# A deeper norm pipeline in the K/Q rotary phase, and a different queue and semaphore for the first ternary weight stripe

A Trainium2 kernel in raw Bass for eight cores, reviewed for correctness before it was run.

## The reference

~~~python
import numpy as np
import jax
import jax.numpy as jnp
def _softmax(x, axis=-1):
    return jax.nn.softmax(x, axis=axis)
def _gelu(x):
    return jax.nn.gelu(x, approximate=True)
def _silu(x):
    return jax.nn.silu(x)
def _sigmoid(x):
    return jax.nn.sigmoid(x)
def _layernorm(x, axis=-1, eps=1e-5):
    m = jnp.mean(x, axis=axis, keepdims=True)
    v = jnp.var(x, axis=axis, keepdims=True)
    return (x - m) / jnp.sqrt(v + eps)
def _scatter_add(tgt, idx, src, axis=0):
    return tgt.at[idx].add(src)
def _segment_sum(src, seg, n):
    return jax.ops.segment_sum(src, seg, n)
kernel_name = 'mk_seq_preln_d1_jaxref_2048_b43df5'
def setup_inputs(seed: int = 0):
    np.random.seed(seed)
    _w = jnp.asarray
    def _L0_attn_setup():
        import jax, jax.numpy as jnp
        import numpy as np
        D_MODEL = 2048
        NUM_HEADS = 16
        D_HEAD = D_MODEL // NUM_HEADS
        ROPE_THETA = 10000.0
        MAX_SEQ_LEN = 2048
        NEG_INF = -1e+30
        def _rope_tables(seq_len):
            pos = jnp.arange(seq_len, dtype=jnp.float32)[:, None]
            i = jnp.arange(0, D_HEAD, 2, dtype=jnp.float32)
            freqs = 1.0 / ROPE_THETA ** (i / D_HEAD)
            angles = pos * freqs
            return (jnp.cos(angles), jnp.sin(angles))
        def _apply_rope(x, cos, sin):
            x1 = x[..., 0::2]
            x2 = x[..., 1::2]
            r1 = x1 * cos - x2 * sin
            r2 = x1 * sin + x2 * cos
            return jnp.stack([r1, r2], axis=-1).reshape(x.shape)
        key = jax.random.key(seed)
        ks = jax.random.split(key, 5)
        b, s = (2, 2048)
        scale = 1.0 / np.sqrt(D_MODEL)
        return {'x': jax.random.normal(ks[0], (b, s, D_MODEL), jnp.float32), 'Wq': jax.random.normal(ks[1], (D_MODEL, D_MODEL), jnp.float32) * scale, 'bq': jnp.zeros((D_MODEL,), jnp.float32), 'Wk': jax.random.normal(ks[2], (D_MODEL, D_MODEL), jnp.float32) * scale, 'bk': jnp.zeros((D_MODEL,), jnp.float32), 'Wv': jax.random.normal(ks[3], (D_MODEL, D_MODEL), jnp.float32) * scale, 'bv': jnp.zeros((D_MODEL,), jnp.float32), 'Wo': jax.random.normal(ks[4], (D_MODEL, D_MODEL), jnp.float32) * scale, 'bo': jnp.zeros((D_MODEL,), jnp.float32)}
    _L0_attn_in = _L0_attn_setup()
    def _L0_ffn_setup():
        import jax, jax.numpy as jnp
        import numpy as np
        EPS = 1e-05
        def _weight_quant(w):
            scale = jnp.clip(jnp.mean(jnp.abs(w)), EPS, None)
            wq = jnp.clip(jnp.round(w / scale), -1.0, 1.0) * scale
            return w + jax.lax.stop_gradient(wq - w)
        def _act_quant(x):
            scale = 127.0 / jnp.clip(jnp.max(jnp.abs(x), axis=-1, keepdims=True), EPS, None)
            xq = jnp.clip(jnp.round(x * scale), -128.0, 127.0) / scale
            return x + jax.lax.stop_gradient(xq - x)
        def _bitlinear(x, w):
            return jnp.einsum('...i,oi->...o', _act_quant(x), _weight_quant(w))
        key = jax.random.key(seed)
        k1, k2, k3, k4 = jax.random.split(key, 4)
        d_model, d_ffn = (2048, 8192)
        B, S = (4, 2048)
        x = jax.random.normal(k1, (B, S, d_model), dtype=jnp.float32)
        w_gate = jax.random.normal(k2, (d_ffn, d_model), dtype=jnp.float32) * d_model ** (-0.5)
        w_up = jax.random.normal(k3, (d_ffn, d_model), dtype=jnp.float32) * d_model ** (-0.5)
        w_down = jax.random.normal(k4, (d_model, d_ffn), dtype=jnp.float32) * d_ffn ** (-0.5)
        return {'x': x, 'w_gate': w_gate, 'w_up': w_up, 'w_down': w_down}
    _L0_ffn_in = _L0_ffn_setup()
    _d = {
        "L0_attn_x": _L0_attn_in["x"],
        "L0_attn_Wq": _L0_attn_in["Wq"],
        "L0_attn_bq": _L0_attn_in["bq"],
        "L0_attn_Wk": _L0_attn_in["Wk"],
        "L0_attn_bk": _L0_attn_in["bk"],
        "L0_attn_Wv": _L0_attn_in["Wv"],
        "L0_attn_bv": _L0_attn_in["bv"],
        "L0_attn_Wo": _L0_attn_in["Wo"],
        "L0_attn_bo": _L0_attn_in["bo"],
        "L0_ffn_w_gate": _L0_ffn_in["w_gate"],
        "L0_ffn_w_up": _L0_ffn_in["w_up"],
        "L0_ffn_w_down": _L0_ffn_in["w_down"],
    }
    _x0 = _d["L0_attn_x"]
    _d["L0_attn_x"] = jax.random.normal(jax.random.fold_in(jax.random.key(seed), 1), (4, 4096, 2048), dtype=_x0.dtype)
    del _x0
    return _d
def reference(L0_attn_x, L0_attn_Wq, L0_attn_bq, L0_attn_Wk, L0_attn_bk, L0_attn_Wv, L0_attn_bv, L0_attn_Wo, L0_attn_bo, L0_ffn_w_gate, L0_ffn_w_up, L0_ffn_w_down):
    def _L0_attn_ref(x, Wq, bq, Wk, bk, Wv, bv, Wo, bo):
        import jax, jax.numpy as jnp
        import numpy as np
        D_MODEL = 2048
        NUM_HEADS = 16
        D_HEAD = D_MODEL // NUM_HEADS
        ROPE_THETA = 10000.0
        MAX_SEQ_LEN = 2048
        NEG_INF = -1e+30
        def _rope_tables(seq_len):
            pos = jnp.arange(seq_len, dtype=jnp.float32)[:, None]
            i = jnp.arange(0, D_HEAD, 2, dtype=jnp.float32)
            freqs = 1.0 / ROPE_THETA ** (i / D_HEAD)
            angles = pos * freqs
            return (jnp.cos(angles), jnp.sin(angles))
        def _apply_rope(x, cos, sin):
            x1 = x[..., 0::2]
            x2 = x[..., 1::2]
            r1 = x1 * cos - x2 * sin
            r2 = x1 * sin + x2 * cos
            return jnp.stack([r1, r2], axis=-1).reshape(x.shape)
        b, s, _ = x.shape
        q = x @ Wq.T + bq
        k = x @ Wk.T + bk
        v = x @ Wv.T + bv
        def split(t):
            return t.reshape(b, s, NUM_HEADS, D_HEAD).transpose(0, 2, 1, 3)
        q, k, v = (split(q), split(k), split(v))
        cos, sin = _rope_tables(s)
        q = _apply_rope(q, cos, sin)
        k = _apply_rope(k, cos, sin)
        scores = jnp.einsum('bhqd,bhkd->bhqk', q, k) / jnp.sqrt(jnp.float32(D_HEAD))
        causal = jnp.tril(jnp.ones((s, s), dtype=bool))
        scores = jnp.where(causal[None, None], scores, NEG_INF)
        attn = jax.nn.softmax(scores, axis=-1)
        out = jnp.einsum('bhqk,bhkd->bhqd', attn, v)
        out = out.transpose(0, 2, 1, 3).reshape(b, s, D_MODEL)
        return out @ Wo.T + bo
    def _L0_ffn_ref(x, w_gate, w_up, w_down):
        import jax, jax.numpy as jnp
        import numpy as np
        EPS = 1e-05
        def _weight_quant(w):
            scale = jnp.clip(jnp.mean(jnp.abs(w)), EPS, None)
            wq = jnp.clip(jnp.round(w / scale), -1.0, 1.0) * scale
            return w + jax.lax.stop_gradient(wq - w)
        def _act_quant(x):
            scale = 127.0 / jnp.clip(jnp.max(jnp.abs(x), axis=-1, keepdims=True), EPS, None)
            xq = jnp.clip(jnp.round(x * scale), -128.0, 127.0) / scale
            return x + jax.lax.stop_gradient(xq - x)
        def _bitlinear(x, w):
            return jnp.einsum('...i,oi->...o', _act_quant(x), _weight_quant(w))
        gate = _bitlinear(x, w_gate)
        up = _bitlinear(x, w_up)
        return _bitlinear(jax.nn.silu(gate) * up, w_down)
    x = L0_attn_x
    x = x + _L0_attn_ref(_layernorm(x, axis=-1), L0_attn_Wq, L0_attn_bq, L0_attn_Wk, L0_attn_bk, L0_attn_Wv, L0_attn_bv, L0_attn_Wo, L0_attn_bo)
    x = x + _L0_ffn_ref(_layernorm(x, axis=-1), L0_ffn_w_gate, L0_ffn_w_up, L0_ffn_w_down)
    return x
~~~

## The kernel before

This version passed the check below.

Parts that the change does not touch are left out, as marked.

~~~python
import numpy as np
from contextlib import ExitStack
import concourse.bass as bass
import concourse.mybir as mybir
from concourse.bass_utils import run_bass_kernel_spmd
F32 = mybir.dt.float32
BF16 = mybir.dt.bfloat16
FP8 = mybir.dt.float8e4
I32 = mybir.dt.int32
AF = mybir.ActivationFunctionType
ALU = mybir.AluOpType
AX = mybir.AxisListType
D = 2048
S = 4096
NH = 16
DH = 128
DF = 8192
OWN = 2048
NIC = D // 128
NW_OWN = OWN // 512
NW_KV = S // 512
NKB = S // 128
TWO_PI = 2.0 * np.pi
CH = float(np.round(TWO_PI * 2 ** 11) * 2.0 ** -11)
CM = float(np.round((TWO_PI - CH) * 2 ** 25) * 2.0 ** -25)
CL = float(np.round((TWO_PI - CH - CM) * 2 ** 39) * 2.0 ** -39)
CR = float(np.float32(TWO_PI - CH - CM - CL))
IH = float(np.float32(1.0 / TWO_PI))
IL = float(np.float32(1.0 / TWO_PI - IH))
PH = float(np.float32(np.pi / 2))
PM2 = float(np.float32(np.pi / 2 - PH))
PL2 = float(np.float32(np.pi / 2 - PH - PM2))
PIM = float(np.nextafter(np.float32(np.pi), np.float32(0.0)))
MAGIC = float(3 * 2 ** 51)
RND = float(3 * 2 ** 22)
SCALE = float(np.float32(1.0 / np.sqrt(128.0)))
class _RInst:
# ... lines 38 to 40 left out
    def then_inc(self, sem, val=1):
        self.incs.append((sem, val))
        return self
class Rec:
    FUSE = ("tensor_tensor", "tensor_scalar", "scalar_tensor_tensor", "tensor_copy",
# ... lines 46 to 50 left out
    def _op(self, meth, *a, **k):
        inst = _RInst()
        self.ops.append((meth, a, k, inst))
        return inst
    def __getattr__(self, meth):
# ... lines 56 to 86 left out
def build_program(upto=99):
    nc = bass.Bass("TRN2", target_bir_lowering=False)
    d_xkv = nc.dram_tensor("xkv", [S, D], F32, kind="ExternalInput")
    d_WqT = nc.dram_tensor("WqT", [D, D], F32, kind="ExternalInput")
    d_WkT = nc.dram_tensor("WkT", [D, D], F32, kind="ExternalInput")
    d_WvT = nc.dram_tensor("WvT", [D, D], F32, kind="ExternalInput")
    d_WoT = nc.dram_tensor("WoT", [D, D], F32, kind="ExternalInput")
    d_bqT = nc.dram_tensor("bqT", [128, NH], F32, kind="ExternalInput")
    d_bkT = nc.dram_tensor("bkT", [128, NH], F32, kind="ExternalInput")
    d_bqS = nc.dram_tensor("bqS", [128, NH], F32, kind="ExternalInput")
    d_bkS = nc.dram_tensor("bkS", [128, NH], F32, kind="ExternalInput")
    d_bvb = nc.dram_tensor("bvb", [128, D], F32, kind="ExternalInput")
    d_bob = nc.dram_tensor("bob", [128, D], F32, kind="ExternalInput")
    d_wgT = nc.dram_tensor("wgT", [D, DF], F32, kind="ExternalInput")
    d_wuT = nc.dram_tensor("wuT", [D, DF], F32, kind="ExternalInput")
    d_wdT = nc.dram_tensor("wdT", [DF, D], F32, kind="ExternalInput")
    d_qpos = nc.dram_tensor("qpos", [1, OWN], F32, kind="ExternalInput")
    d_pos = nc.dram_tensor("pos", [1, NKB + 128], F32, kind="ExternalInput")
    d_kpos = nc.dram_tensor("kpos", [128, NKB], F32, kind="ExternalInput")
    d_jcol = nc.dram_tensor("jcol", [128, 1], F32, kind="ExternalInput")
    d_sgn = nc.dram_tensor("sgn", [128, 1], F32, kind="ExternalInput")
    d_ident = nc.dram_tensor("ident", [128, 128], F32, kind="ExternalInput")
    d_out = nc.dram_tensor("out", [OWN, D], F32, kind="ExternalOutput")
    d_xlnkv = nc.dram_tensor("xlnkv", [S, D], BF16)
    d_qT = nc.dram_tensor("qTd", [D, OWN], BF16)
    d_kT = nc.dram_tensor("kTd", [D, S], BF16)
    d_v = nc.dram_tensor("vd", [NH, 128, NKB, 128], BF16)
    d_x1 = nc.dram_tensor("x1d", [OWN, D], F32)
    d_xint = nc.dram_tensor("xintd", [OWN, D], BF16)
    d_h = nc.dram_tensor("hd", [NW_OWN, DF // 512, 128, 2048], F32)
    d_w0 = nc.dram_tensor("w0d", [16, 128, 1024], FP8)
    d_wdt = nc.dram_tensor("wdtd", [4, 8, 128, 4096], FP8)
    Y = Rec("sync")
    T = Rec("tensor")
    V = Rec("vector")
    Sc = Rec("scalar")
    G = Rec("gpsimd")
    RECS = [Y, T, V, Sc, G]
    st = ExitStack()
    sems = []
    def mksem(name):
        s = Sem(st.enter_context(nc.semaphore(name)), name)
        sems.append(s)
        return s
    sT = mksem("sT")
# ... lines 132 to 134 left out
    dm = {n: mksem("d_" + n) for n in
          ["misc", "x0", "x1", "xt0", "xt1", "w0", "st0", "st1", "q0", "q1",
           "kv0", "kv1", "c0", "c1", "h0", "h1", "o0", "o1", "p0", "p1",
           "g0", "g1", "u0", "u1", "dd0", "dd1", "wr0", "wr1", "wr2", "tn0",
           "tn1", "wa0", "wa1", "wb0", "wb1", "gx0", "gx1", "gs0", "gs1", "gi",
           "W0", "W1", "W2", "xl0", "xl1", "xl2", "ls0", "ls1", "bv", "bv1", "bv2", "kv2", "kv3", "tw", "ts", "wg0", "wg1", "wg2", "wg3", "l0", "l1", "l2", "hs0", "hs1", "hs2", "wd0", "wd1", "wd2", "wd3",
# ... lines 141 to 150 left out
    sb = lambda name, shape, dt: st.enter_context(nc.sbuf_tensor(name, shape, dt))
# ... lines 152 to 163 left out
    sbA = lambda name, shape, dt: pA.enter_context(nc.sbuf_tensor(name, shape, dt))
# ... lines 165 to 170 left out
    sb01 = lambda name, shape, dt: p01.enter_context(nc.sbuf_tensor(name, shape, dt))
    g_sel = sb01("g_sel", [128, 143], BF16)
    g_nB = sb01("g_nB", [128, 4], F32)
    g_Bd = sb01("g_Bd", [128, NH], F32)
# ... lines 175 to 183 left out
    big = [st.enter_context(nc.psum_tensor(f"big{i}", [128, 1024], F32)) for i in range(2)]
    pb = [big[i // 2][:, (i % 2) * 512:(i % 2 + 1) * 512] for i in range(4)]
    pb += [st.enter_context(nc.psum_tensor(f"pb{i}", [128, 512], F32))[:] for i in (4, 5)]
# ... lines 187 to 193 left out
    def gop(meth, *a, **k):
        wait(G, (sG, sG.v))
        return sG.inc(getattr(G, meth)(*a, **k))
    def top(meth, *a, **k):
        return sT.inc(getattr(T, meth)(*a, **k))
    gop("memset", g_ones_row[:], 1.0)
    gop("memset", g_ones_col[:], 1.0)
    gop("memset", g_onesb[:], 1.0)
    gop("memset", g_sel[:], 0.0)
    gop("memset", g_sel[:, 15:16], 1.0)
    gop("memset", g_Bd[:], 0.0)
    gop("memset", g_c10k[:], 10000.0)
# ... lines 206 to 223 left out
    def load_head(n):
        if n >= len(heads):
            return
        t, h = heads[n]
# ... lines 228 to 236 left out
        W = 1024 * (t + 1)
# ... lines 238 to 243 left out
    with ExitStack() as p1:
        sb1 = lambda name, shape, dt: p1.enter_context(nc.sbuf_tensor(name, shape, dt))
        banks = pb + [p1.enter_context(nc.psum_tensor(f"p1b{i}", [128, 512], F32))[:]
# ... lines 247 to 251 left out
        bvt = sb1("p1_bv", [128, 512], F32)
        vo = [sb1(f"p1_vo{i}", [128, 512], BF16)[:] for i in range(2)]
        vo += [bvt[:, i * 256:(i + 1) * 256].bitcast(BF16) for i in range(2)]
        lnS = sb1("p1_lnS", [128, 3 * 32], F32)
        wcol = sb1("p1_wcol", [128, 64], F32)
        wtot = g_wtot
        wat = [R1[:, 4096 + i * 1024:5120 + i * 1024] for i in range(2)]
        posr = W0f[0:1, 1792:1952]
        qposr = vo[0][0:1, 0:256].bitcast(F32)
        xsem = [dm["xl0"], dm["xl1"], dm["xl2"]]
        x7 = xT[7][:].bitcast(F32)
        xb = [R1[:, 0:2048], R1[:, 2048:4096], x7[:, 0:2048]]
        lnb = [R1[:, 4096:5120].bitcast(BF16), x7[:, 2048:3072].bitcast(BF16)]
        NEARLY = 28
# ... lines 266 to 290 left out
        KQ = [(k, g) for k in ("k", "q") for g in range(8)]
        WV = [W0f, W1f, W2f, W1f]
        WSRC = {"v": d_WvT, "k": d_WkT, "q": d_WqT}
# ... lines 294 to 316 left out
        wait(T, (sV, sV.v), memtok)
        top("matmul", banks[7][:, 0:1], g_ones_row[:], g_c127[:], start=True, stop=True)
        wait(T, misctok)
        top("matmul", banks[6][:, 0:128], g_ones_row[:], qposr, start=True, stop=True)
        wait(V, (sT, sT.v), misctok)
        vop("tensor_copy", g_rec127[:], banks[7][:, 0:1])
# ... lines 323 to 331 left out
        def ln_stats(b):
# ... lines 333 to 342 left out
            return (sS, sS.v)
        def ln_norm(b, rtok):
            sl = xslot[b]
            so = lslot[b]
            st3 = lnS[:, (b % 3) * 32:(b % 3 + 1) * 32]
            wait(V, rtok)
            vop("scalar_tensor_tensor", st3[:, 29:30], st3[:, 24:25], -1.0, st3[:, 28:29],
                ALU.mult, ALU.mult)
# ... lines 351 to 359 left out
        def turn(b):
# ... lines 361 to 364 left out
            for half in range(2):
# ... lines 366 to 373 left out
                if half == 0:
                    wait(Sc, (sT, sT.v), *x7free[b // 4])
                    sS.inc(Sc.activation(dst, src, AF.Identity))
                    toks.append((sS, sS.v))
                else:
                    wait(V, (sT, sT.v), *x7free[b // 4])
                    sV.inc(V.tensor_copy(dst, src))
                    toks.append((sV, sV.v))
                tfree[half] = toks[-1]
            lfree[so] = (sT, sT.v)
            xttok[b] = toks
        x7free = {w: [] for w in range(NW_KV)}
        vsem = [dm["vs0"], dm["vs1"], dm["vs2"], dm["vs3"]]
        vfree = [None] * 4
        nbank = [0]
        nvo = [0]
        vlast = {}
        def v_unit(b, g):
# ... lines 392 to 405 left out
            wait(V, (sT, sT.v), bvtok[g])
            if vfree[e]:
                wait(V, vfree[e])
            sV.inc(V.tensor_tensor(vo[e], banks[bk], bvbuf[g], ALU.add))
            bankfree[bk] = (sV, sV.v)
            wait(Y, (sV, sV.v))
            vsem[e].inc(Y.dma_start(
                d_v.ap()[g * 4:(g + 1) * 4, :, b, :].rearrange("h p d -> p h d"),
                vo[e].rearrange("p (h d) -> p h d", h=4)), 16)
            vfree[e] = (vsem[e], vsem[e].v)
        for b in range(NKB + 2):
            if b < NKB:
# ... lines 418 to 438 left out
        for mi, (wd, Rr, Cc) in enumerate([(d_wgT, D, DF), (d_wuT, D, DF)]):
            for ti in range(Rr // 128):
                for c in range(Cc // 1024):
                    items.append((mi, wd.ap()[ti * 128:(ti + 1) * 128, c * 1024:(c + 1) * 1024]))
        wsem = [dm["wb0"], dm["wb1"]]
        wfree = [(sV, sV.v)] * 2
        wi = [0]
        wpend = []
        def wa_load():
            k = wi[0]
            if k >= len(items):
                return
            wi[0] += 1
            sl = k % 2
            wait(Y, wfree[sl])
            wsem[sl].inc(Y.dma_start(wat[sl], items[k][1]), 16)
            wpend.append((k, (wsem[sl], wsem[sl].v)))
        def wa_reduce():
            if not wpend:
# ... lines 458 to 489 left out
        NT = NKB + 128
        def tables():
# ... lines 492 to 500 left out
            wait(T, tok, bankfree[bk], postok)
            top("matmul", banks[bk][:, 0:1], g_ones_row[:], tsm[0:1, 1:2], start=True, stop=True)
            top("matmul", banks[bk][:, 128:128 + NT], g_ones_row[:], posr, start=True,
                stop=True)
            wait(Sc, (sT, sT.v))
# ... lines 506 to 540 left out
                vop("scalar_tensor_tensor", w2, w1, c, w2, ALU.mult, ALU.add)
            vop("tensor_scalar", w2, w2, PIM, -PIM, ALU.min, ALU.max)
            wait(Sc, (sV, sV.v))
            sop("activation", ttab, w2, AF.Sin)
            yield
            wait(V, (sS, sS.v))
            sinb, cosb = ttab[:, 0:NKB], ttab[:, NT:NT + NKB]
            vop("tensor_scalar", tbase[:, 0:32], cosb, 1.0, None, ALU.mult)
            vop("tensor_scalar", tbase[:, 32:64], sinb, -1.0, None, ALU.mult)
            vop("tensor_scalar", tbase[:, 64:96], sinb, g_sgn[:], None, ALU.mult)
            vop("tensor_scalar", tbase[:, 96:128], cosb, g_sgn[:], None, ALU.mult)
        Ctab = R1[:, 0:4096]
        Stab = W2f[:]
        def table_block(b, which):
            sinP, cosP = ttab[:, NKB:NT], ttab[:, NT + NKB:2 * NT]
            tab, c0 = (Ctab, 0) if which == 0 else (Stab, 64)
            out = tab[:, b * 128:(b + 1) * 128]
            vop("tensor_scalar", out, cosP, tbase[:, c0 + b:c0 + b + 1], None, ALU.mult)
            vop("scalar_tensor_tensor", out, sinP, tbase[:, c0 + 32 + b:c0 + 33 + b], out,
                ALU.mult, ALU.add)
        bvtok[2] = bv_load(2, vfree[2], vfree[3])
        tsteps, tdone, tabq = tables(), [], list(range(NKB))
        for g in (2, 3):
            if g == 3:
                bvtok[3] = bv_load(3, (sV, sV.v))
                wait(V, vlast[2])
            for b in range(NKB):
                v_unit(b, g)
                wa_step()
                if g == 2:
                    if not tdone and next(tsteps, 1):
                        tdone.append(1)
                    for _ in range(2 if tdone else 0):
                        if tabq:
                            table_block(tabq.pop(0), 0)
                else:
                    table_block(b, 1)
            while g == 2 and tabq:
                table_block(tabq.pop(0), 0)
        vend = (sV, sV.v)
        qs = [W1f[:, i * 512:(i + 1) * 512] for i in range(2)]
        t1 = [W1f[:, 1024 + i * 512:1536 + i * 512] for i in range(2)]
        t2 = W1f[:, 2048:2560]
        ro = [W1f[:, 2560 + i * 256:2816 + i * 256].bitcast(BF16) for i in range(3)]
        sq = [W1f[:, 3328 + i * 256:3584 + i * 256].bitcast(BF16) for i in range(3)]
        ones128 = bvt[:, 256:384]
        nmk, nmq = bvt[:, 0:128], bvt[:, 128:256]
        vop("memset", bvt[:, 0:256], 0.0)
        vop("memset", ones128, 1.0)
        identf = bvt[:, 384:512]
        wait(V, identtok)
        vop("tensor_copy", identf, g_ident[:])
        nmtok = (sV, sV.v)
        pN = banks[7]
        pNfree = [(sV, sV.v)]
        qsfree = [(sV, sV.v)] * 2
        rofree = [[(sV, sV.v)]] * 3
        sqfree = [(sV, sV.v)] * 3
        rsem = [dm["r0"], dm["r1"], dm["r2"]]
        ropeq = []
        sqq = []
        normq = []
        wait(Sc, vend)
        def rope_tail():
            i, kind, h, w, nw, qtok, bk = ropeq.pop(0)
            e, e3 = i % 2, i % 3
            bT, bs = (g_bkT, g_bkS) if kind == "k" else (g_bqT, g_bqS)
            c0 = w * 512 if kind == "k" else w * 1024
            wait(V, qtok)
            sV.inc(V.scalar_tensor_tensor(t1[e], banks[bk], bT[:, h:h + 1],
                                          Ctab[:, c0:c0 + 512], ALU.add, ALU.mult))
            bankfree[bk] = (sV, sV.v)
            vop("scalar_tensor_tensor", t2, qs[e], bs[:, h:h + 1], Stab[:, c0:c0 + 512],
                ALU.add, ALU.mult)
            qsfree[e] = (sV, sV.v)
            wait(V, *rofree[e3])
            vop("tensor_tensor", ro[e3], t1[e], t2, ALU.add)
            rtok = (sV, sV.v)
            wait(Y, rtok)
            dst = d_kT if kind == "k" else d_qT
            rsem[e3].inc(Y.dma_start(
                dst.ap()[h * 128:(h + 1) * 128, w * 512:(w + 1) * 512], ro[e3]), 16)
            sqq.append((i, kind, h, w, nw, rtok, (rsem[e3], rsem[e3].v)))
        def square():
            i, kind, h, w, nw, rtok, dtok = sqq.pop(0)
            e3 = i % 3
            wait(Sc, rtok, sqfree[e3])
            sS.inc(Sc.activation(sq[e3], ro[e3], AF.Square))
            rofree[e3] = [dtok, (sS, sS.v)]
            normq.append((i, kind, h, w, nw, (sS, sS.v)))
        def norm():
            i, kind, h, w, nw, stok = normq.pop(0)
            e3 = i % 3
            wait(T, stok)
            if w == 0:
                wait(T, pNfree[0])
            top("matmul", pN, g_sel[:, 15 - w:143 - w], sq[e3],
                start=(w == 0), stop=(w == nw - 1))
            sqfree[e3] = (sT, sT.v)
            if w == nw - 1:
                wait(V, (sT, sT.v))
                nm = nmk if kind == "k" else nmq
                vop("tensor_reduce", nm[0:16, h:h + 1], pN[0:16, :], AX.X, ALU.max)
                pNfree[0] = (sV, sV.v)
        i = 0
        wlast = {}
        wait(V, vlast[3])
        wait(Sc, vlast[3])
        for gi, u in enumerate(KQ):
            kind, g = u
            wb = wbuf[u]
            nw = NW_KV if kind == "k" else NW_OWN
            if gi + 1 < len(KQ):
                W_load(KQ[gi + 1], vend if gi == 0 else wlast[gi - 1])
            if gi == 10:
                stored = [(s, s.v) for s in rsem + vsem]
            if gi == 12:
                wait(Y, wlast[7], *stored)
                for n in range(3):
                    load_head(n)
            for hh in range(2):
                h = g * 2 + hh
                for w in range(nw):
                    xw = w if kind == "k" else 2 * w
                    bk = nbank[0] % 7
                    nbank[0] += 1
                    wait(T, wtok[u], bankfree[bk])
                    for ic in range(NIC):
                        m = T.matmul(banks[bk], wb[:, ic * 256 + hh * 128:
                                                   ic * 256 + (hh + 1) * 128],
                                     xT[xw][:, ic * 512:(ic + 1) * 512],
                                     start=(ic == 0), stop=(ic == NIC - 1))
                    sT.inc(m)
                    mtok = (sT, sT.v)
                    e = i % 2
                    wait(Sc, mtok, qsfree[e])
                    sS.inc(Sc.activation(qs[e][0:64, :], banks[bk][64:128, :], AF.Identity))
                    sS.inc(Sc.activation(qs[e][64:128, :], banks[bk][0:64, :], AF.Identity))
                    qtok = (sS, sS.v)
                    ropeq.append((i, kind, h, w, nw, qtok, bk))
                    if len(ropeq) > 1:
                        rope_tail()
                    if len(sqq) > 1:
                        square()
                    if len(normq) > 1:
                        norm()
                    wa_step()
                    i += 1
            wlast[gi] = (sT, sT.v)
        while ropeq:
            rope_tail()
        while sqq:
            square()
        while normq:
            norm()
        while wpend:
            wa_reduce()
        wait(T, (sV, sV.v), *[bankfree[b] for b in (3, 4)])
        for j, nm in enumerate((nmk, nmq)):
            sT.inc(T.transpose(banks[3 + j][:, 0:128], nm, identf))
            wait(V, (sT, sT.v))
            vop("tensor_reduce", g_nB[0:16, j:j + 1], banks[3 + j][0:16, 0:16], AX.X, ALU.max)
        wait(Sc, (sV, sV.v))
        sop("activation", g_nB[0:16, 0:2], g_nB[0:16, 0:2], AF.Ln)
        wait(V, (sS, sS.v))
        vop("tensor_tensor", g_nB[0:16, 2:3], g_nB[0:16, 0:1], g_nB[0:16, 1:2], ALU.add)
        wait(Sc, (sV, sV.v))
        sop("activation", g_nB[0:16, 3:4], g_nB[0:16, 2:3], AF.Exp, bias=0.0, scale=0.5)
        wait(V, (sS, sS.v))
        vop("tensor_scalar", g_Bd[0:16, :], g_ident[0:16, 0:16], g_nB[0:16, 3:4], -SCALE,
            ALU.mult, ALU.mult)
        wait(T, (sV, sV.v), bankfree[5])
        top("matmul", banks[5][:, 0:NH], ones128, g_Bd[:], start=True, stop=True)
        wait(V, (sT, sT.v))
        vop("tensor_copy", g_negB[:], banks[5][:, 0:NH])
        barrier_all()
    p01.close()
    if upto == 2:
        return nc, st, RECS
    NTB = OWN // 128
    with ExitStack() as p2:
        p2l = ExitStack()
        p2r = ExitStack()
        sb2 = lambda name, shape, dt: p2l.enter_context(nc.sbuf_tensor(name, shape, dt))
        sb3 = lambda name, shape, dt: p2r.enter_context(
            nc.sbuf_tensor(name, shape, dt, side="right"))
        sbk = lambda name, shape, dt: p2.enter_context(
            nc.sbuf_tensor(name, shape, dt, side="right"))
        pb67 = [st.enter_context(nc.psum_tensor(f"p2b{i}", [128, 512], F32)) for i in (6, 7)]
        psum_s, psum_o = pb67
        ctxp = [pb[4], pb[5]]
        x1b = [sbk(f"p2_x1{i}", [128, D], F32) for i in range(2)]
        xib = sbk("p2_xi", [128, D], BF16)
        bst = sbk("p2_bst", [128, 24], F32)
        bag = [sbk(f"p2_bag{i}", [128, 2], F32) for i in range(2)]
        rs = [sbk(f"p2_rs{i}", [128, 1], F32) for i in range(2)]
        cw = [sbk(f"p2_cw{i}", [128, 1], F32) for i in range(6)]
        g_bob = sb3("p2_bob", [128, D], F32)
        xres = [sb3(f"p2_xr{i}", [128, D], F32) for i in range(2)]
        Wosb = sb3("p2_Wo", [128, NIC * D], BF16)
        ctxT1 = sb3("p2_ctxT1", [128, NH * 512], BF16)
        ctxT = [ctxT0, ctxT1]
        NEB = 4
        LAG = 3
# ... lines 745 to 794 left out
        def ln2(tb):
# ... lines 796 to 846 left out
            return [stats(0), stats(1), stats(2), stats(3), aggr, fmax, fmin, cols, scale, rnd,
                    lambda: lndone.append(tb)]
        def wo_group(w, g, bank):
            tbl, dmc = g // 4, g % 4
# ... lines 851 to 869 left out
            def evac():
# ... lines 871 to 878 left out
                if dmc == 3:
# ... lines 880 to 882 left out
                    if nxt:
                        pend[tb + 2] = nxt
                        vq.append(nxt)
            return [mm(c) for c in range(NH)]
        WOB = {0: psum_o[:], 1: pb[0], 2: pb[1], 3: pb[2], 4: pb[3]}
# ... lines 888 to 896 left out
        for n, (t, h) in enumerate(heads):
            pl = pairs_of(t)
            for i, pr in enumerate(pl):
                steps.append((n, t, h, i, len(pl), pr))
        done = []
        epi = []
        def consume(g):
# ... lines 904 to 924 left out
            if i == np_ - 1:
                hdone[n] = (sT, sT.v)
                epi.append((n, t, h, (sT, sT.v)))
        def epilogue():
            n, t, h, tok = epi.pop(0)
# ... lines 930 to 950 left out
        def tern0(j, step):
# ... lines 952 to 963 left out
            else:
# ... lines 965 to 969 left out
                wait(G, (sV, sV.v))
                dm["ts"].inc(G.dma_start(d_w0.ap()[j], two[:]), 16)
                tstok[0] = (dm["ts"], dm["ts"].v)
        for g in range(len(steps) + LAG):
            if g < len(steps):
                n, t, h, i, np_, (ka, kb, c0) = steps[g]
                if t == NW_OWN - 1 and 1 <= h <= 8 and i % 8 in (0, 4, 6):
# ... lines 977 to 982 left out
                if i == 0:
                    fillrate = -(-4 * len(fillq) // (3 * np_))
                bank = big[g % 2]
                wait(T, scfree[g % 2])
# ... lines 987 to 1003 left out
                if c0 is not None:
# ... lines 1005 to 1008 left out
                    etok = (sV, sV.v)
                done.append(etok)
                for _ in range(fillrate):
                    if fillq:
                        fillq.pop(0)()
            if g >= LAG:
                consume(g - LAG)
            if epi:
                epilogue()
            if g < 96 and g % 6 == 5:
                wait(G, (sS, sS.v))
                wo_load(1)
            if MEAN0 <= g < MEAN0 + 16:
                mi, hop = (g - MEAN0) // 8, (g - MEAN0) % 8
                col = g_wtot[:, 2 * mi:2 * mi + 1]
                tot = g_wtot[0:1, 4 + mi:5 + mi]
                if hop == 0:
                    vop("tensor_tensor", col, col, g_wtot[:, 2 * mi + 1:2 * mi + 2], ALU.add)
                    mtok = (sV, sV.v)
                elif hop == 3:
                    wait(T, mtok)
                    top("matmul", psum_o[0:1, 0:1], col, g_ones_col[:], start=True, stop=True)
                    wait(V, (sT, sT.v))
                    vop("tensor_scalar", tot, psum_o[0:1, 0:1], 1.0 / (D * DF), 1e-5, ALU.mult,
                        ALU.max)
                    mtok = (sV, sV.v)
                elif hop == 6:
                    wait(T, mtok)
                    top("matmul", psum_o[:, 0:1], g_ones_row[:], tot, start=True, stop=True)
                    wait(V, (sT, sT.v))
                    for t_s, f in zip(wstats[mi], (-1.0, 0.5, -0.5)):
                        vop("tensor_scalar", t_s[:], psum_o[:, 0:1], f, None, ALU.mult)
                    wofree[0] = (sV, sV.v)
            if vq and (g >= len(steps) or steps[g][5][2] is None):
                vq.pop(0)()
        wofree.update({b: scfree[0] for b in (1, 2)})
        wofree.update({b: scfree[1] for b in (3, 4)})
        attn = [(s, s.v) for s in (sT, sS, sV)] + [tstok[0]]
        p2l.close()
        pA.close()
        NFW = DF // 512
        NTOK = OWN // 128
        pbx = pb + [p[:] for p in pb67]
        p4 = st.enter_context(ExitStack())
        sb4 = lambda name, shape, dt: p4.enter_context(nc.sbuf_tensor(name, shape, dt))
        ones128 = sb4("p4_ones", [128, 128], F32)
        identf = sb4("p4_identf", [128, 128], F32)
        diag = [sb4(f"p4_diag{i}", [128, 128], F32) for i in range(4)]
        hacc = sb4("p4_hacc", [128, OWN], F32)
        colg = sb4("p4_colg", [128, NTOK], F32)
        colu = sb4("p4_colu", [128, NTOK], F32)
        p4f = ExitStack()
        sbf = lambda name, shape, dt: p4f.enter_context(nc.sbuf_tensor(name, shape, dt))
        wg0 = sbf("p4_wg0", [128, 2 * NIC * 512], FP8)
        wgt, wut = [wg0[:, 0:8192]], [wg0[:, 8192:16384]]
        xiT = [sbf(f"p4_xiT{w}", [128, NIC * 512], BF16) for w in range(2)]
        Cg = sbf("p4_Cg", [128, OWN], F32)
        for e in (Y, G, V, Sc):
            wait(e, *attn)
        for j in range(16):
            ob = (wgt, wut)[j % 2][0]
            dm["dd1"].inc(Y.dma_start(ob[:, (j // 2) * 1024:(j // 2 + 1) * 1024], d_w0.ap()[j]),
                          16)
        w0tok = (dm["dd1"], dm["dd1"].v)
        gop("memset", ones128[:], 1.0)
        gop("memset", hacc[:], 0.0)
        hacctok = (sG, sG.v)
        vop("tensor_copy", identf[:], g_ident[:])
        xts = [dm["xt1"], dm["h0"], dm["x0"], dm["x1"]]
        xtok = {}
        def xi_load(w):
            wait(Y, xistored[4 * w + 3])
            for ic in range(NIC):
                xts[w].inc(Y.dma_start(
                    xiT[w][:, ic * 512:(ic + 1) * 512],
                    d_xint.ap()[w * 512:(w + 1) * 512, ic * 128:(ic + 1) * 128],
                    transpose=True), 16)
            xtok[w] = (xts[w], xts[w].v)
        def row_prep(col):
            for b in range(4):
                vop("tensor_scalar", diag[b][:], identf[:], col[:, b:b + 1], None, ALU.mult)
            return (sV, sV.v)
        def row_mm(bank, *free):
            wait(T, hacctok, *free)
            for b in range(4):
                m = T.matmul(pbx[bank][:, b * 128:(b + 1) * 128], ones128[:], diag[b][:],
                             start=True, stop=True)
            sT.inc(m)
        def gate_row(w, bank):
            wait(V, (sT, sT.v))
            vop("tensor_copy", Cg[:, w * 512:(w + 1) * 512], pbx[bank][:])
        def gate_cols(w):
            c = slice(w * 4, w * 4 + 4)
            vop("tensor_scalar", colg[:, c], g_sxinv[:, c], swn_g[:], None, ALU.mult)
            vop("tensor_scalar", colu[:, c], g_sxinv[:, c], swn_u[:], None, ALU.mult)
            return row_prep(colg[:, c])
        rowfree = [ctxfree[0], ctxfree[1]]
        xi_load(0)
        xi_load(1)
        for g in range(16):
            if g % 4 == 0 and g < 12:
                dtok = gate_cols(g // 4)
            for f in wo_group(3, g, g % 5):
                f()
            if g % 4 == 2 and g < 12:
                row_mm(4 + (g // 4) % 2, dtok, rowfree[(g // 4) % 2])
            if g % 4 == 3 and g < 12:
                gate_row(g // 4, 4 + (g // 4) % 2)
                rowfree[(g // 4) % 2] = (sV, sV.v)
            for _ in range(3):
                if vq:
                    vq.pop(0)()
        wodone = [(sT, sT.v), (sV, sV.v), (sS, sS.v)] + [(xs, xs.v) for xs in xsem]
        p2r.close()
        sbr = lambda name, shape, dt: p2r.enter_context(
            nc.sbuf_tensor(name, shape, dt, side="right"))
        if True:
            xiT += [sbr(f"p4_xiT{w}", [128, NIC * 512], BF16) for w in (2, 3)]
            wfb = [sbr(f"p4_wf{i}", [128, 2048], F32) for i in range(3)]
            wpb = sbr("p4_wp", [128, 2048], BF16)
            wg1 = sbr("p4_wg1", [128, 2 * NIC * 512], FP8)
            wgt.append(wg1[:, 0:8192])
            wut.append(wg1[:, 8192:16384])
            wdb = [sbr(f"p4_wdb{i}", [128, 2048], FP8) for i in range(2)]
            hb = [sbr(f"p4_hb{i}", [128, 512], F32) for i in range(3)]
# ... lines 1134 to 1144 left out
            def w_load(src, k):
# ... lines 1146 to 1148 left out
                wlsem[sl].inc(Y.dma_start(wfb[sl][:].rearrange("p (c o) -> p c o", c=src.shape[1])
                                          if len(src.shape) == 3 else wfb[sl][:], src), 16)
                return (wlsem[sl], wlsem[sl].v)
            def tern_a(k, ltok, tau):
# ... lines 1153 to 1160 left out
            def stripe_jobs(fw):
                slf = fw % 2
                jobs = []
                for grp in range(4):
                    for wT, ob, tau, ntau in [(d_wgT, wgt[slf], tau_g, ntau_g),
                                              (d_wuT, wut[slf], tau_u, ntau_u)]:
                        src = wT.ap()[grp * 512:(grp + 1) * 512,
                                      fw * 512:(fw + 1) * 512].rearrange(
                            "(c p) o -> p c o", p=128)
                        jobs.append((src, ob[:, grp * 2048:(grp + 1) * 2048], tau, ntau,
                                     None))
                return jobs
            def down_jobs(fw):
                jobs = []
                for ti in range((fw - 7) * 8, (fw - 6) * 8) if 7 <= fw < 15 else ():
                    jobs.append((d_wdT.ap()[ti * 128:(ti + 1) * 128, :], wdb[ti % 2][:],
                                 tau_d, ntau_d, ti))
                return jobs
# ... lines 1179 to 1187 left out
            def mean_load():
                k = wmn[0]
                if k < DF // 128:
# ... lines 1191 to 1193 left out
                    wmsem[k % 2].inc(G.dma_start(wmb[k % 2][:],
                                                 d_wdT.ap()[k * 128:(k + 1) * 128, :]), 16)
                    wmq.append((k, (wmsem[k % 2], wmsem[k % 2].v)))
            def mean_sum():
                if wmq:
# ... lines 1199 to 1204 left out
            def mean_down(bank, free):
                wait(V, wmfree[0], wmfree[1])
                vop("tensor_reduce", wmean[:, 0:1], wmcol[:], AX.X, ALU.add)
                wait(T, (sV, sV.v), free)
                top("matmul", pbx[bank][:, 0:1], ones128[:], wmean[:, 0:1], start=True,
                    stop=True)
                wait(V, (sT, sT.v))
# ... lines 1212 to 1218 left out
            def feed_load():
                if queue:
                    k = job[0]
                    job[0] += 1
                    j = queue.pop(0)
                    loaded.append((k, j, w_load(j[0], k)))
            stripefree = [None, None]
            def tern_first():
# ... lines 1227 to 1244 left out
            sttok = {}
            sttok[0] = w0tok
            last15 = []
            w3 = 0
# ... lines 1249 to 1270 left out
            QG = [(w, g) for w in range(NW_OWN) for g in range(16)]
# ... lines 1272 to 1275 left out
            def q_load():
                k = len(ql)
                if k < len(QG):
                    sl = k % 3
                    if lfree[sl]:
                        wait(G, lfree[sl])
                    wait(G, *htoks[QG[k]])
                    lsem[sl].inc(G.dma_start(wfb[sl][:], d_h.ap()[QG[k][0], QG[k][1]]), 16)
                    ql.append((lsem[sl], lsem[sl].v))
            def q_do(*frees):
                k = nq[0]
# ... lines 1287 to 1326 left out
            def wd_load():
                k = len(wl)
                if k < len(wq):
                    w, dmc, c = wq[k]
                    sl = k % 4
                    if wdfree2[sl]:
                        wait(Y, wdfree2[sl])
                    wdsem[sl].inc(Y.dma_start(wds[sl], d_wdt.ap()[dmc, c]), 16)
                    wl.append((wdsem[sl], wdsem[sl].v))
            for fw in range(NFW):
                slf = fw % 2
                if fw + 1 < NFW:
                    queue += stripe_jobs(fw + 1)
                queue += down_jobs(fw)
                while queue and len(loaded) < 3:
                    feed_load()
                units = [(fs, w) for fs in range(4) for w in range(NW_OWN)]
                if fw in (0, NFW - 1):
                    units.sort(key=lambda u: u[1])
                if True:
                    for u, (fs, w) in enumerate(units):
# ... lines 1348 to 1363 left out
                        while vq and i < 12:
                            vq.pop(0)()
                            if len(vq) % 3 == 0:
                                break
                        if fw == 0 and w3 is not None and not vq:
# ... lines 1369 to 1420 left out
                        sS.inc(Sc.activation(abb[e][:], h[:], AF.Abs))
                        htoks.setdefault((w, fw), []).append((hs, hs.v))
                        hfree[i % 3] = [(hs, hs.v), (sS, sS.v)]
                        if fw == NFW - 1 and u >= 8:
                            q_do(last15[(u - 8) // 4])
                            q_load()
                        if fw == NFW - 1 and u % 4 == 3:
                            last15.append(utok)
                        late.append((e, w, (sS, sS.v)))
                        if i >= 12 and i % 3 != 2:
                            mean_sum()
# ... lines 1432 to 1441 left out
            xsem = [dm[f"xi{i}"] for i in range(4)]
            osem = [dm[f"ob{i}"] for i in range(4)]
            xfree = [None] * 4
            ofree = [None] * 4
# ... lines 1446 to 1451 left out
            for w in range(NW_OWN):
# ... lines 1453 to 1456 left out
                for dmc in range(4):
                    base = (dmc % 2) * 4
                    xt = []
                    for tbl in range(4):
# ... lines 1461 to 1463 left out
                        xsem[tbl].inc(Sc.dma_start(
                            x1in[tbl], d_x1.ap()[tb * 128:(tb + 1) * 128,
                                                 dmc * 512:(dmc + 1) * 512]), 16)
                        xt.append((xsem[tbl], xsem[tbl].v))
                    wait(T, *[bfree[base + tbl] for tbl in range(4)])
                    for c in range(8):
# ... lines 1470 to 1535 left out
def host_inputs(inputs):
# ... lines 1537 to 1564 left out
    jcol = np.tile(np.arange(64, dtype=np.float32), 2).reshape(128, 1)
    sgn = np.repeat(np.array([-1.0, 1.0], np.float32), 64).reshape(128, 1)
    in_maps = []
    for c in range(8):
        b, par = c // 2, c % 2
        idx = own_index(par)
        kvi = kv_index(par)
        in_maps.append(dict(
            xkv=np.ascontiguousarray(x[b][kvi]),
            WqT=WqT, WkT=WkT, WvT=WvT, WoT=WoT,
# ... lines 1575 to 1592 left out
~~~

## The change

The rotary phase squares each rotated tile and feeds it to a ones-row matmul that sums norms. A fourth square buffer, taken from the idle V staging tile `vo[0]`, lets the norm matmul trail one unit further behind, so TensorE waits less on ScalarE. After attention, the sixteen loads of the pre-quantised stripe `d_w0` into `wg0` move from the sync queue to the gpsimd queue. They use the semaphore `wg2`, which leaves the sync queue free for the transposing `xi_load` transfers.

~~~diff
--- before.py
+++ after.py
@@ -594,9 +594,10 @@
         pN = banks[7]
         pNfree = [(sV, sV.v)]
         qsfree = [(sV, sV.v)] * 2
         rofree = [[(sV, sV.v)]] * 3
-        sqfree = [(sV, sV.v)] * 3
+        sq.append(vo[0])
+        sqfree = [(sV, sV.v)] * 3 + [vfree[0]]
         rsem = [dm["r0"], dm["r1"], dm["r2"]]
         ropeq = []
         sqq = []
         normq = []
@@ -622,22 +623,22 @@
                 dst.ap()[h * 128:(h + 1) * 128, w * 512:(w + 1) * 512], ro[e3]), 16)
             sqq.append((i, kind, h, w, nw, rtok, (rsem[e3], rsem[e3].v)))
         def square():
             i, kind, h, w, nw, rtok, dtok = sqq.pop(0)
-            e3 = i % 3
-            wait(Sc, rtok, sqfree[e3])
-            sS.inc(Sc.activation(sq[e3], ro[e3], AF.Square))
+            e3, e4 = i % 3, i % 4
+            wait(Sc, rtok, sqfree[e4])
+            sS.inc(Sc.activation(sq[e4], ro[e3], AF.Square))
             rofree[e3] = [dtok, (sS, sS.v)]
             normq.append((i, kind, h, w, nw, (sS, sS.v)))
         def norm():
             i, kind, h, w, nw, stok = normq.pop(0)
-            e3 = i % 3
+            e4 = i % 4
             wait(T, stok)
             if w == 0:
                 wait(T, pNfree[0])
-            top("matmul", pN, g_sel[:, 15 - w:143 - w], sq[e3],
+            top("matmul", pN, g_sel[:, 15 - w:143 - w], sq[e4],
                 start=(w == 0), stop=(w == nw - 1))
-            sqfree[e3] = (sT, sT.v)
+            sqfree[e4] = (sT, sT.v)
             if w == nw - 1:
                 wait(V, (sT, sT.v))
                 nm = nmk if kind == "k" else nmq
                 vop("tensor_reduce", nm[0:16, h:h + 1], pN[0:16, :], AX.X, ALU.max)
@@ -681,9 +682,9 @@
                     if len(ropeq) > 1:
                         rope_tail()
                     if len(sqq) > 1:
                         square()
-                    if len(normq) > 1:
+                    if len(normq) > 2:
                         norm()
                     wa_step()
                     i += 1
             wlast[gi] = (sT, sT.v)
@@ -1066,11 +1067,11 @@
         for e in (Y, G, V, Sc):
             wait(e, *attn)
         for j in range(16):
             ob = (wgt, wut)[j % 2][0]
-            dm["dd1"].inc(Y.dma_start(ob[:, (j // 2) * 1024:(j // 2 + 1) * 1024], d_w0.ap()[j]),
+            dm["wg2"].inc(G.dma_start(ob[:, (j // 2) * 1024:(j // 2 + 1) * 1024], d_w0.ap()[j]),
                           16)
-        w0tok = (dm["dd1"], dm["dd1"].v)
+        w0tok = (dm["wg2"], dm["wg2"].v)
         gop("memset", ones128[:], 1.0)
         gop("memset", hacc[:], 0.0)
         hacctok = (sG, sG.v)
         vop("tensor_copy", identf[:], g_ident[:])
~~~

## The check

The check is the build for the chip, then a run in the instruction-level simulator with its race detector on. The run must end, and the outputs must be finite and agree with the reference within bounds. The ways it can end:

A. it passes
B. a data race: two accesses to the same memory (SBUF, PSUM or DRAM) that nothing orders, a PSUM bank conflict among them
C. a semaphore race: a wait that different increments can meet, or an increment or clear that is not ordered with a wait and can change what the wait sees
D. deadlock or hang: instructions wait on each other for ever, whether the build finds the cycle, the simulator stops, or the run times out
E. NaN or inf turns up in an output or on the way
F. wrong values: finite, but they differ from the reference by more than the check allows
G. a read of memory that was never written or still holds another tile's data, or an access out of bounds
H. the build refuses the kernel: no space, an operand or instruction that the hardware rules do not allow, or a check of the builder such as low-precision accumulation
I. the chip stops the program with an error

## The review, before the run

**Square ring, four slots.** At iteration i the code runs `rope_tail` for i-1, `square` for i-2 and, with `len(normq) > 2`, `norm` for i-4.
- `square(i-2)` writes slot (i-2)%4, last read by `norm(i-6)`. That norm was issued at iteration i-2 and stored its token in `sqfree[e4]`. Token and slot agree.
- Drain: after the last iteration N-1, `normq` holds N-4 and N-3. `rope_tail` then handles N-1, and `square` runs for N-2 and N-1. Four squares are then pending in four distinct slots. Slot (N-1)%4 was released by `norm(N-5)`, which the last iteration issued. It fits exactly.
- With three slots this depth would have overwritten a live tile. All three index sites (`square`, the matmul operand, `sqfree`) moved to `e4`.

**`ro` ring.** It stays at three. `rope_tail(i)` at iteration i+1 needs `square(i-3)`, issued at iteration i-1. `rofree[e3]` still carries both the store DMA and the ScalarE token.

**`vo[0]` as the fourth slot.**
- It is a [128, 512] BF16 access pattern, the same shape and dtype as the `W1f` slices.
- Its last writer is VectorE in `v_unit`. Its last reader is the store to `d_v`, recorded as `vfree[e] = (vsem[e], vsem[e].v)`. The append comes after all V units, so `vfree[0]` is the final store and not None.
- ScalarE waits on it before the first write at i = 3. Successive stores on that semaphore are serialised by `wait(V, vfree[e])`, so the count is unambiguous.
- `bvt`, which holds `nmk`, `nmq`, `ones128` and `identf`, backs `vo[2]` and `vo[3]` only. `qposr` was consumed early.
- Square fills the tile completely before the matmul reads it.

**PSUM accumulation in `pN`.** Rope matmuls use `nbank[0] % 7`, so bank 7 stays private. Norms remain in order. `start=(w == 0)` waits `pNfree[0]`, set after the reduction. The later norm does not interleave accumulation groups, and the drain empties `normq` before `nmk` and `nmq` are transposed.

**Cycles.** ScalarE waits for norms issued two iterations earlier. TensorE waits for squares from earlier iterations. No wait points at later work.

**`d_w0` reload.**
- `for e in (Y, G, V, Sc): wait(e, *attn)` gives gpsimd the same gate sync had. `attn` holds the final `sT`, `sS`, `sV` and the last `ts` token, so all sixteen stores of `d_w0` have landed.
- The destination overlaps closed left-side pools. Their compute users are covered by those tokens, and the outgoing DMA from `two` by `ts`.
- Sixteen loads add 256 to `wg2`. `w0tok` is taken after the loop, and `sttok[0] = w0tok` carries it to the consumer.
- Source and destination are both FP8, and a plain copy is allowed on the gpsimd queue. The memsets that follow touch other tiles.
- `wg0` is first rewritten for stripe 2, under the existing `stripefree` mechanism.

**Least trusted place: `dm["wg2"]`.** The name exists in the list, but any other users are not visible. `wlsem` and `wmsem` are defined in omitted lines. If `wg2` were a member of either, a later load could add 16 while some of these sixteen are in flight. A wait for the 256 could then be met by the wrong transfers, because the Trainium skill's DMA page says completions are not FIFO and increments from different transfers can fill one count. Use by gpsimd DMAs in an earlier, finished phase would be harmless, since the token value includes earlier counts. Changing the name along with the queue suggests that a semaphore free for gpsimd was chosen on purpose. Neighbouring rings (`ts`, `l0..l2`, `wd0..wd3`) appear to have their own names.

**Numerics and space.** The arithmetic is identical, there is no new allocation, and the largest visible count is modest.

Chances: A 0.70, B 0.06, C 0.14, D 0.03, E 0.01, F 0.02, G 0.01, H 0.02, I 0.01.

Forecast: A.

## The result

The version passed the check.

## An earlier try

An earlier version of this change failed with a data race:

~~~text
RaceCondition: Serialization hazard (transpose DMA then transpose DMA): the earlier instruction completes at semaphore $118 >= 80 and engine SP has only waited for $118 >= 0 when the current instruction issues; two descriptor streams (different issuing engines or SWDGE queues) may have crossbar transposes in flight at the same time. On trn2 both complete with status ok while whole source rows can land in the wrong columns of both destinations. Make that engine wait for the value the earlier instruction completes at, its full completion count: a smaller count, or waiting only until the earlier instruction has issued, is not enough.
Earlier instruction:
I-36103 : ACT DmaTransposeAnt out=[dt.bfloat16@p4_xiT1_set+2048:[[8192, 128], [1, 512]]] in=[dt.bfloat16@xintd_set+1049088:[[2048, 512], [1, 128]]] tile_src_rows=16 tile_src_cols=128  update:S[d_h0]+=16
Current instruction:
I-1516 :  SP DmaTransposeAnt out=[dt.bfloat16@p4_xiT0_set:[[8192, 128], [1, 512]]] in=[dt.bfloat16@xintd_set:[[2048, 512], [1, 128]]] tile_src_rows=16 tile_src_cols=128  update:S[d_xt1]+=16
~~~

From that version to this one:

~~~diff
--- before.py
+++ after.py
@@ -589,19 +589,20 @@
         vop("memset", ones128, 1.0)
         identf = bvt[:, 384:512]
         wait(V, identtok)
         vop("tensor_copy", identf, g_ident[:])
         nmtok = (sV, sV.v)
         pN = banks[7]
         pNfree = [(sV, sV.v)]
         qsfree = [(sV, sV.v)] * 2
         rofree = [[(sV, sV.v)]] * 3
-        sqfree = [(sV, sV.v)] * 3
+        sq.append(vo[0])
+        sqfree = [(sV, sV.v)] * 3 + [vfree[0]]
         rsem = [dm["r0"], dm["r1"], dm["r2"]]
         ropeq = []
         sqq = []
         normq = []
         wait(Sc, vend)
         def rope_tail():
             i, kind, h, w, nw, qtok, bk = ropeq.pop(0)
             e, e3 = i % 2, i % 3
             bT, bs = (g_bkT, g_bkS) if kind == "k" else (g_bqT, g_bqS)
@@ -617,32 +618,32 @@
             vop("tensor_tensor", ro[e3], t1[e], t2, ALU.add)
             rtok = (sV, sV.v)
             wait(Y, rtok)
             dst = d_kT if kind == "k" else d_qT
             rsem[e3].inc(Y.dma_start(
                 dst.ap()[h * 128:(h + 1) * 128, w * 512:(w + 1) * 512], ro[e3]), 16)
             sqq.append((i, kind, h, w, nw, rtok, (rsem[e3], rsem[e3].v)))
         def square():
             i, kind, h, w, nw, rtok, dtok = sqq.pop(0)
-            e3 = i % 3
-            wait(Sc, rtok, sqfree[e3])
-            sS.inc(Sc.activation(sq[e3], ro[e3], AF.Square))
+            e3, e4 = i % 3, i % 4
+            wait(Sc, rtok, sqfree[e4])
+            sS.inc(Sc.activation(sq[e4], ro[e3], AF.Square))
             rofree[e3] = [dtok, (sS, sS.v)]
             normq.append((i, kind, h, w, nw, (sS, sS.v)))
         def norm():
             i, kind, h, w, nw, stok = normq.pop(0)
-            e3 = i % 3
+            e4 = i % 4
             wait(T, stok)
             if w == 0:
                 wait(T, pNfree[0])
-            top("matmul", pN, g_sel[:, 15 - w:143 - w], sq[e3],
+            top("matmul", pN, g_sel[:, 15 - w:143 - w], sq[e4],
                 start=(w == 0), stop=(w == nw - 1))
-            sqfree[e3] = (sT, sT.v)
+            sqfree[e4] = (sT, sT.v)
             if w == nw - 1:
                 wait(V, (sT, sT.v))
                 nm = nmk if kind == "k" else nmq
                 vop("tensor_reduce", nm[0:16, h:h + 1], pN[0:16, :], AX.X, ALU.max)
                 pNfree[0] = (sV, sV.v)
         i = 0
         wlast = {}
         wait(V, vlast[3])
         wait(Sc, vlast[3])
@@ -676,19 +677,19 @@
                     wait(Sc, mtok, qsfree[e])
                     sS.inc(Sc.activation(qs[e][0:64, :], banks[bk][64:128, :], AF.Identity))
                     sS.inc(Sc.activation(qs[e][64:128, :], banks[bk][0:64, :], AF.Identity))
                     qtok = (sS, sS.v)
                     ropeq.append((i, kind, h, w, nw, qtok, bk))
                     if len(ropeq) > 1:
                         rope_tail()
                     if len(sqq) > 1:
                         square()
-                    if len(normq) > 1:
+                    if len(normq) > 2:
                         norm()
                     wa_step()
                     i += 1
             wlast[gi] = (sT, sT.v)
         while ropeq:
             rope_tail()
         while sqq:
             square()
         while normq:
@@ -1061,31 +1062,31 @@
         sbf = lambda name, shape, dt: p4f.enter_context(nc.sbuf_tensor(name, shape, dt))
         wg0 = sbf("p4_wg0", [128, 2 * NIC * 512], FP8)
         wgt, wut = [wg0[:, 0:8192]], [wg0[:, 8192:16384]]
         xiT = [sbf(f"p4_xiT{w}", [128, NIC * 512], BF16) for w in range(2)]
         Cg = sbf("p4_Cg", [128, OWN], F32)
         for e in (Y, G, V, Sc):
             wait(e, *attn)
         for j in range(16):
             ob = (wgt, wut)[j % 2][0]
-            dm["dd1"].inc(Y.dma_start(ob[:, (j // 2) * 1024:(j // 2 + 1) * 1024], d_w0.ap()[j]),
+            dm["wg2"].inc(G.dma_start(ob[:, (j // 2) * 1024:(j // 2 + 1) * 1024], d_w0.ap()[j]),
                           16)
-        w0tok = (dm["dd1"], dm["dd1"].v)
+        w0tok = (dm["wg2"], dm["wg2"].v)
         gop("memset", ones128[:], 1.0)
         gop("memset", hacc[:], 0.0)
         hacctok = (sG, sG.v)
         vop("tensor_copy", identf[:], g_ident[:])
         xts = [dm["xt1"], dm["h0"], dm["x0"], dm["x1"]]
         xtok = {}
-        def xi_load(w, q=Y, part=range(NIC)):
-            wait(q, xistored[4 * w + 3])
-            for ic in part:
-                xts[w].inc(q.dma_start(
+        def xi_load(w):
+            wait(Y, xistored[4 * w + 3])
+            for ic in range(NIC):
+                xts[w].inc(Y.dma_start(
                     xiT[w][:, ic * 512:(ic + 1) * 512],
                     d_xint.ap()[w * 512:(w + 1) * 512, ic * 128:(ic + 1) * 128],
                     transpose=True), 16)
             xtok[w] = (xts[w], xts[w].v)
         def row_prep(col):
             for b in range(4):
                 vop("tensor_scalar", diag[b][:], identf[:], col[:, b:b + 1], None, ALU.mult)
             return (sV, sV.v)
         def row_mm(bank, *free):
@@ -1098,24 +1099,24 @@
             wait(V, (sT, sT.v))
             vop("tensor_copy", Cg[:, w * 512:(w + 1) * 512], pbx[bank][:])
         def gate_cols(w):
             c = slice(w * 4, w * 4 + 4)
             vop("tensor_scalar", colg[:, c], g_sxinv[:, c], swn_g[:], None, ALU.mult)
             vop("tensor_scalar", colu[:, c], g_sxinv[:, c], swn_u[:], None, ALU.mult)
             return row_prep(colg[:, c])
         rowfree = [ctxfree[0], ctxfree[1]]
         xi_load(0)
+        xi_load(1)
         for g in range(16):
             if g % 4 == 0 and g < 12:
                 dtok = gate_cols(g // 4)
             for f in wo_group(3, g, g % 5):
                 f()
-            xi_load(1, Sc, [g])
             if g % 4 == 2 and g < 12:
                 row_mm(4 + (g // 4) % 2, dtok, rowfree[(g // 4) % 2])
             if g % 4 == 3 and g < 12:
                 gate_row(g // 4, 4 + (g // 4) % 2)
                 rowfree[(g // 4) % 2] = (sV, sV.v)
             for _ in range(3):
                 if vq:
                     vq.pop(0)()
         wodone = [(sT, sT.v), (sV, sV.v), (sS, sS.v)] + [(xs, xs.v) for xs in xsem]
~~~

## Which parts matter

Each of these was run through the same check:

- the change without its part at lines 598 to 598 (from `sqfree = [(sV, sV.v)] * 3`) of the kernel before: was refused by the build ("IndexError: list index out of range /   line 1585, in kernel: nc = build() /   line 1526, in build: nc, st, RECS = build_program(upto)")
- the change without its part at lines 626 to 628 (from `e3 = i % 3`) of the kernel before: failed with a data race ("RaceCondition: Single-core race (core 0) / WRITE(p1_W1) without proper synchronization with prior op READ(p1_W1) which is PE instruction #2713, but this WRITE is only synchronized with PE instructions through #2712. / Prior Instruction I-5346 :  PE Matmult out=[dt.float32@p1b7_set:[[512, 128], [1, 512]]] in=[dt.bfloat16@p1_W1_set+6656:[[8192, 128], [1, 512]], dt.bfloat16@g_sel_set+11:[[143, 128], [1, 128]]] start_tensor_calc=False stop_tensor_calc=False tile_size=(128, 128) tile_position=(0, 0)  update:S[sT]++1")
- the change without its part at lines 1070 to 1072 (from `dm["dd1"].inc(Y.dma_start(ob[:, (j // 2) * 1024:(j // 2 + 1) * 1024], `) of the kernel before: passed the check

## Why

**The square ring.** At trip i the loop runs `rope_tail` for i-1, `square` for i-2 and, because of `if len(normq) > 2:`, `norm` for i-4. `square(i-2)` writes slot (i-2)%4. That slot was last read by `norm(i-6)`, issued at trip i-2, which left its token through `sqfree[e4] = (sT, sT.v)`. The write waits on it in `wait(Sc, rtok, sqfree[e4])`.

**The run without the `square` part decides that the indices must agree.** There `square` wrote and waited by i%3 while `norm` read and freed by i%4. The matmul in the report reads `p1_W1_set+6656` as bf16, which is f32 column 3328, so `sq[0]`. Its `g_sel_set+11` gives w = 4, which only a K unit reaches.

For K units i = 8h + w, so w = 4 always means i%4 = 0, in line with `sq[0]`. That norm follows the matmuls of unit i+4 on TensorE. ScalarE has waited on TensorE no further than those matmuls (`wait(Sc, mtok, qsfree[e])`) when it issues `square(i+2)`. This fits "only synchronized with PE instructions through #2712". With i%3, slot (i+2)%3 can also be `sq[0]`. With i%4 on both sides, i and i+2 never share a slot.

**The free-token list.** Without `+ [vfree[0]]` and the append, slot 3 does not exist. That run was refused with "IndexError: list index out of range".

**Depth and drain.** There are 16·8 + 16·4 = 192 units. After the last trip `normq` holds N-4 and N-3. The drain adds the squares of N-2 and N-1 before any norm, so four tiles are live in four slots. Slot (N-1)%4 was freed by `norm(N-5)` in the last trip. Three slots would still fit in the steady loop, but the drain's last square would overwrite the tile of N-4 (not run).

**`vo[0]` as slot 3.** Its last user as V staging is the store to `d_v`. `vfree[e] = (vsem[e], vsem[e].v)` records that store's completion, and the list is built after all V units. The first write by ScalarE is `square(3)`, which waits on that token. Using a plain `(sV, sV.v)` for this slot would by itself order the write after VectorE but not after the outgoing store (not run).

**`pN`.** Norms stay in order. `wait(T, pNfree[0])` holds the next group until VectorE has reduced bank 7, and the rope matmuls use `nbank[0] % 7`. A longer lag changes neither.

**The stripe load.** `for e in (Y, G, V, Sc): wait(e, *attn)` gates gpsimd as it gated sync. `attn` includes `tstok[0]`, so the stores into `d_w0` have landed. `w0tok` is taken after all sixteen loads, 256 counts above the starting value. The kernel without this part also passed, so correctness does not need the move.

**The earlier try.** It sent the transposes of `xiT[1]` through ACT while those of `xiT[0]` went through SP. The two named transfers are ic = 4 of w = 1 (2048/512; 5·16 = 80) and ic = 0 of w = 0. SP had waited for nothing on `d_h0`. Here `xi_load` issues each of its transposes from `Y`, so these all go through one stream. The loads moved to gpsimd are plain local copies, which need no serialisation against a transpose.

**Not settled.** Any other users of `wg2` would be in lines left out, and the consumer of `w0tok` is in lines left out. The pass reports no semaphore race there but does not show why. No run isolates `vfree[0]`, and no timing is shown.

## On a chip

A pass shows the orderings and values the simulator models; whether either change saves time on a chip is not shown. The DMA page of the Trainium skill says gpsimd descriptors are generated in software on the Q7 cores, and the SBUF page says this can stall while VectorE runs in a 2-port mode. That bears on the speed of the moved loads, not on their result.

## The review in hindsight

The forecast of A was right. The deciding step was "Token and slot agree": it paired `square(i-2)` with `norm(i-6)`, then checked that "All three index sites (`square`, the matmul operand, `sqfree`) moved to `e4`". The run with `square` left on i%3 failed with a data race, so that was the right thing to count. The drain count of four live tiles and the `vfree[0]` reading also hold against the code as printed.

One statement is right but does not say where it applies: "With three slots this depth would have overwritten a live tile." In the steady loop, `square(i-2)` would reuse the slot of i-5, and `norm(i-5)` was issued one trip earlier with its token stored. Only the drain, where the last two squares run before any norm, needs the fourth slot. Naming the drain there would have made the statement exact.

`wg2` as the place of least trust, with 0.14 on C, was a fair reserve, since any other users cannot be read; neither the version nor the run without the move failed there.

The review checked the moved loads for order and dtype and called them a plain copy, but did not say how they stand beside the transposes of `xi_load`. The earlier try failed on transposes from two engines, so a line noting that a plain local copy needs no serialisation against a transpose would have closed that suspicion.

## What to carry to other kernels

When a ring gains a slot, check that producer, consumer and free-token list all use the same modulus and the same length: one site left behind gave a data race here, and a short list stopped the build. When work moves to another DMA queue, first ask whether it transposes. Transposes issued from two engines must be serialised by the full completion count, as the DMA page of the Trainium skill says, while plain copies within one core need no such wait on the transpose's account. Waits for shared data and reused memory are still needed, and remote writes are a separate hazard beside a transpose.
